# A change to a kernel

A Trainium2 kernel in raw Bass. Each change is traced through the code before it is run; then its result is given, and at the end why.

## The inputs

From the reference program:

~~~python
kernel_name = 'mk_gnn_preln_d4_gnn_r32_650ca6'
~~~

The reference program's inputs, by name, type and shape:

~~~text
x: float32 [3125, 128]
src: int32 [100000]
dst: int32 [100000]
L0_gnn_W1: float32 [128, 256]
L0_gnn_b1: float32 [256]
L0_gnn_W2: float32 [256, 128]
L0_gnn_b2: float32 [128]
L0_gnn_eps: float32 []
L1_gnn_W1: float32 [128, 128]
L1_gnn_b1: float32 [128]
L1_gnn_W2: float32 [128, 128]
L1_gnn_b2: float32 [128]
L2_gnn_W1: float32 [4, 128, 128]
L2_gnn_b1: float32 [4, 128]
L2_gnn_W2: float32 [4, 128, 128]
L2_gnn_b2: float32 [4, 128]
L2_gnn_gamma: float32 [4, 128]
L2_gnn_beta: float32 [4, 128]
L3_gnn_l1_w: float32 [3, 128, 128]
L3_gnn_l1_b: float32 [3, 128]
L3_gnn_bn_gamma: float32 [384]
L3_gnn_bn_beta: float32 [384]
L3_gnn_l2_w: float32 [3, 384, 128]
L3_gnn_l2_b: float32 [3, 128]
L3_gnn_fp_w: float32 [384, 128]
L3_gnn_fp_b: float32 [128]
~~~

## The kernel

This version passes the check below. Parts that the changes do not touch are left out, as marked.

~~~python
from contextlib import ExitStack
import concourse.bass as bass
from concourse import mybir
F32 = mybir.dt.float32
BF16 = mybir.dt.bfloat16
F16 = mybir.dt.float16
I32 = mybir.dt.int32
ALU = mybir.AluOpType
ACT = mybir.ActivationFunctionType
AX = mybir.AxisListType
P = 128
CH = 128
GC = 2
# ... lines 14 to 17 left out
GW = 20
EPS = 1e-5
PAD_SRC = -10000000
class Line:
# ... lines 22 to 26 left out
    def sync(self):
        self.eng.wait_ge(self.sem, self.off + self.n)
    def loop(self, times, per):
        start, off = self.n, self.off
        with self.eng.Fori(0, times) as i:
            self.off = off + i * per
            yield i
            assert self.n - start == per, (self.n - start, per)
        self.off, self.n = off, start + times * per
def divisor(n, most):
    return max(d for d in range(1, most + 1) if n % d == 0)
def build(nc, a, out):
# ... lines 39 to 41 left out
    PN = divisor(N, P)
    NT = N // PN
    assert NT % 4 == 1 and NT % 5 == 0
    NB = NT // 5
    BT = 5
    HT = (NT - 1) // 2
# ... lines 48 to 50 left out
    QG = divisor(G, P)
    KR = G // QG
    NCH = G * GC
    STEPS = G // (2 * HG)
    NTP = NT + NT % 2
    REST = WIN - 1
    KWP = NTP + REST * NT
    assert REST * NT <= 512 and KWP % 2 == 0 and NT * WIN < 2048
    AW = N + WIN
# ... lines 60 to 63 left out
    HC = HG * GC
    assert (2 * HC) % RING == 0 and HC >= RING + HG and HC % 2 == 0 and NCH % 2 == 0
    LAYERS = a["L2_gnn_W1"].shape[0]
    FW = P + 2
    X0 = P
# ... lines 69 to 74 stand in the diff
        def sb(name, shape, dt):
            return ctx.enter_context(nc.sbuf_tensor(name, shape, dt))
        def sem(name):
            return ctx.enter_context(nc.semaphore(name))
        def dram(name, shape, dt):
# ... lines 80 to 86 left out
        ADJ = sb("ADJ", [P, NT, AW], BF16)
        HPb = sb("HPb", [P, max(NT * 2 * FW, RING * OHW + 2 * HC * P + NT * GW, 8 * RW, 60 * P)], BF16)[:, :]
        XRf = sb("XRf", [P, max(NT * P, RW + SRW + KWP // 2 + 8 + P // 2 + GW * NT // 2 + FTW)], F32)[:, :]
        Zf = sb("Zf", [P, max(NT * P, 3 * NCH + (NCH + HC) // 2, 25 * P)], F32)[:, :]
        HP = HPb[:, 0:NT * 2 * FW].bitcast(F16).rearrange("p (t q f) -> p t q f", t=NT, q=2)
        XR = XRf[:, 0:NT * P].rearrange("p (t f) -> p t f", t=NT)
        Zn = Zf[:, 0:NT * P].rearrange("p (t f) -> p t f", t=NT)
        WB = sb("WB", [P, max(4 * P + 6 * NT, 3 * P + 18 * NT)], F32)
        STATS = WB[:, 3 * P:3 * P + 18 * NT].rearrange("p (q t c) -> p q t c", q=3, c=6)
        LNS = WB[:, 4 * P:4 * P + 6 * NT].rearrange("p (t c) -> p t c", c=6)
        BB = sb("BB", [P, P], F32)
        IDF = sb("IDF", [P, P], F32)
        IDB = sb("IDB", [P, P], BF16)
# ... lines 100 to 107 stand in the diff
        B_L0 = sb("B_L0", [P, 2], F32)
        B_L1 = sb("B_L1", [P, 1], F32)
        B_L2 = sb("B_L2", [P, 4, LAYERS], F32)
        B_L3 = sb("B_L3", [P, 4, 3], F32)
        Q_B1, Q_B2, Q_GA, Q_BE = range(4)
        R_B1, R_GA, R_BE, R_B2 = range(4)
        LOT = sb("LOT", [P, P], BF16)
        LOX = sb("LOX", [P, P], BF16)
        ROW = sb("ROW", [1, P], F32)
        PS = ctx.enter_context(nc.psum_tensor("PS", [P, 8, 512], F32))
# ... lines 118 to 124 left out
        DIL = small(NT)
# ... lines 126 to 128 left out
        RS = small(NT)
# ... lines 130 to 136 left out
        CF = small(1)
        BND = small(3)
        BNM = small(2)
# ... lines 140 to 147 left out
        HPf = HPb.bitcast(F32)
# ... lines 149 to 160 left out
        OHK = [HPb[:, k * OHW:k * OHW + KWP] for k in range(RING)]
        c0 = RING * OHW
        OHP = [HPb[:, c0 + k * HC * P:c0 + (k + 1) * HC * P].rearrange("p (n c) -> p n c", c=HC) for k in range(2)]
        OHG = [HPb[:, c0 + k * P:c0 + (k + 1) * P] for k in range(2)]
        c0 += 2 * HC * P
# ... lines 166 to 171 stand in the diff
        lo_d = dram("lo_d", [P, NT, AW], BF16)
        y_d = dram("y_d", [3, P, N], F32)
        q1_d = dram("q1_d", [NT, PN, P], F32)
        AG = [PS[:, 0, :], PS[:, 1, :]]
        TP, P1, P2, P3 = (PS[:, b, :] for b in (2, 3, 4, 5))
# ... lines 177 to 190 left out
        s_goh, s_gox, s_gline, s_glo = (sem("s_g" + n) for n in ("oh", "ox", "line", "lo"))
        s_lol, s_lox, s_lom, s_lod, s_loc = (sem("s_lo" + n) for n in "lxmdc")
# ... lines 193 to 195 left out
        ev = {p: {n: sem(f"{p}_{n}") for n in ("agg red hi hp " + more).split()}
              for p, more in PHASES.items()}
        s_ln = [[sem(f"ln{k}_{m}") for m in range(5)] for k in range(4)]
        s_soft, s_sc = sem("s_soft"), [sem(f"s_sc{m}") for m in range(6)]
        s_bn = {n: sem("bn_" + n) for n in ("var", "sd", "ab", "rel", "tr", "w")}
        s_wt, s_ones = sem("s_wt"), sem("s_ones")
        s_at = {n: sem("at_" + n) for n in ("tr", "act", "dve")}
# ... lines 203 to 442 left out
        def quick_build(role, e):
# ... lines 444 to 526 left out
            if role == "act":
# ... lines 528 to 534 left out
                with e.Fori(0, STEPS) as i:
                    for m in range(2 * HG):
# ... lines 537 to 542 left out
                        to = ADJ[0:PN, :, bass.ds(vals[g] + 1, REST)]
# ... lines 544 to 547 left out
        def general_build(role, e):
            KV = GW * NT
            ACC = PS[:, 0, 0:KV]
            if role == "dve":
# ... lines 552 to 562 left out
                for w in line.loop(GWN, 3):
# ... lines 564 to 573 left out
                    acc = ACC[0:PN].rearrange("p (d t) -> p t d", t=NT)
                    hi = ADJ[0:PN, :, bass.ds(w * GW, GW)]
# ... lines 576 to 579 left out
            if role == "pe":
                def product(w, c, k, first, last):
                    e.wait_ge(s_goh, (w * NCH + c + 1) * 2 + 2)
                    e.matmul(ACC, OHG[k], OHK[k][:, 0:KV], start=first, stop=last,
                             skip_group_check=True).then_inc(s_gox, 1)
# ... lines 585 to 598 left out
        def remainders(e):
            def bring(tiles0, count, turned):
                with e.Fori(0, count) as l:
                    with e.Fori(0, NT) as j:
                        with e.Fori(0, NT) as t:
                            e.wait_ge(s_lom, (tiles0 + l * NT + j) * NT + t + 1)
                            src = lo_d[0:PN, bass.ds(j, 1), bass.ds(t * PN, P)] if turned else \
                                lo_d[0:PN, bass.ds(t, 1), bass.ds(j * PN, P)]
                            e.dma_start(LOT[0:PN, :], src.rearrange("p o d -> p (o d)")).then_inc(s_lol, 16)
            e.wait_ge(s_glo, 16 * (GWN + 1))
            bring(0, 3 + LAYERS, False)
            e.wait_ge(s_lom, (3 + LAYERS) * NT * NT + 1)
            with e.Fori(0, NT) as t:
                with e.Fori(0, NT) as b:
                    m = t * NT + b
                    blk = lo_d[0:PN, bass.ds(t, 1), bass.ds(b * PN, PN)].rearrange("p o d -> p (o d)")
                    e.dma_start(LOX[0:PN, 0:PN], blk).then_inc(s_lod, 16)
                    e.wait_ge(s_loc, m + 1)
                    e.sem_inc(s_null, 1)
                    e.dma_start(blk, LOT[0:PN, 0:PN]).then_inc(s_lod, 16)
                    e.wait_ge(s_lod, (m + 1) * 32)
            bring((3 + LAYERS) * NT, 4, True)
        def layers(role, e, general):
# ... lines 622 to 629 left out
            lo_at = [0]
            if dve:
# ... lines 632 to 635 left out
                e.tensor_tensor(diag, diag, ones, ALU.add).then_inc(s_adj, 1)
                last = ADJ[0:PN, NT - 1, (NT - 1) * PN:NT * PN]
                e.tensor_tensor(last, last, IDB[0:PN, 0:PN], ALU.add).then_inc(s_adj, 1)
            def stats_of(j):
                return e.bn_stats(LNS[0:PN, bass.ds(j, 1), :].rearrange("p o c -> p (o c)"), tile_of(XR, j))
# ... lines 641 to 654 stand in the diff
                me, ve, mo, vo = (LNS[0:PN, :, c] for c in (1, 2, 4, 5))
                mean, var = MV[0:PN, :, 0], MV[0:PN, :, 1]
                line(e.tensor_tensor(mean, me, mo, ALU.add))
                line(e.tensor_tensor(TMP[0:PN], me, mo, ALU.subtract))
                line(e.tensor_tensor(var, ve, vo, ALU.add))
# ... lines 660 to 679 left out
                for b in range(NB + 1):
                    if b < NB:
                        for m in range(MINE):
                            j = b * BT + m
                            line(e.tensor_scalar(Zn[0:PN, j, :], XR[0:PN, j, :], RS[0:PN, j:j + 1],
                                                 NBI[0:PN, j:j + 1], ALU.mult, ALU.add))
                        line.sync()
# ... lines 687 to 693 stand in the diff
                e.wait_ge(stats, 1)
                e.activation(SDV[0:PN], MV[0:PN, :, 1], ACT.Sqrt, bias=EPSC[0:PN]).then_inc(sd, 1)
            def normalize_rest(k, ph):
                stats, sd, z, rs, za = s_ln[k]
                e.wait_ge(rs, 1)
                for b in range(NB):
                    for m in range(MINE, BT):
                        j = b * BT + m
                        e.activation(Zn[0:PN, j, :], XR[0:PN, j, :], ACT.Relu, bias=NBI[0:PN, j:j + 1],
# ... lines 703 to 709 stand in the diff
                if act:
                    deviation(k)
                    normalize_rest(k, ph)
            def split(ph, wait_z):
# ... lines 714 to 724 stand in the diff
                line.sync()
                line(e.tensor_tensor(TMP[0:PN], v, hi, ALU.subtract))
                line.sync()
                line(e.tensor_scalar(lo, TMP[0:PN], LOW, None, ALU.mult))
                line.sync()
            def tiles(ph, base, post, per=None):
                if per:
                    loop = line.loop(HT, 2 * per)
                    for i in loop:
                        for k in range(2):
                            post(i * 2 + k, k, base + i * 2 + k + 1)
                else:
                    with e.Fori(0, HT) as i:
# ... lines 738 to 768 stand in the diff
                            lhs = ADJ[0:PN, t, bass.ds(j * PN, P)]
                        mm = e.matmul(AG[k][:, 0:2 * width], lhs, HP[0:PN, t, :, 0:width], start=(t == 0),
                                      stop=(t == NT - 1), skip_group_check=general)
                    if general:
                        with e.Fori(0, NT) as t:
                            m = (lo0 + base + j) * NT + t
                            e.wait_ge(s_lol, (m + 1) * 16)
                            mm = e.matmul(AG[k][:, 0:2 * width], LOT[0:PN, :],
                                          HP[0:PN, bass.ds(t, 1), :, 0:width].rearrange("p o q f -> p (o q) f"),
                                          start=False, stop=True, skip_group_check=True)
                            mm.then_inc(s_lom, 1)
                        e.wait_ge(s_lom, (lo0 + base + j + 1) * NT + 1)
                        e.sem_inc(E_["agg"], 1)
                    else:
# ... lines 783 to 792 stand in the diff
                    stages(NT - 1, 0, base + NT, q)
            def tile_of(X, j):
                return X[0:PN, bass.ds(j, 1), :].rearrange("p o f -> p (o f)")
            def parts_sum(E_, k, n, to, width=P, scale=None, factor=1.0, plus=None):
                done(E_["agg"], n)
                step, width = width, min(width, to.shape[1])
                to = to[:, 0:width]
                hi, lo = AG[k][0:PN, 0:width], AG[k][0:PN, step:step + width]
# ... lines 801 to 815 left out
            def z_of(j):
                return Zf[0:PN, bass.ds(j * P, P)]
            s0w, s1w = ST[0:PN, 0, :], ST[0:PN, 1, :]
            s0, s1 = s0w[:, 0:P], s1w[:, 0:P]
            E0 = ev["L0"]
# ... lines 821 to 827 stand in the diff
                line(e.memset(HP[0:PN, :, 0, X0], 1.0))
                line(e.memset(HP[0:PN, :, 1, X0], 0.0))
                line.sync()
                e.sem_inc(s_ones, 1)
# ... lines 832 to 836 left out
            if dve:
                def post(j, k, n):
                    line(e.tensor_scalar(s1, z_of(j), EPSL[0:PN], None, ALU.mult))
                    line.sync()
                    done(E0["tr"], n - 1)
                    done(E0["agg"], n)
                    line(e.tensor_copy(DEG[0:PN, bass.ds(j, 1)], AG[k][0:PN, X0:X0 + 1]))
                    parts_sum(E0, k, n, s0, X0 + 1, plus=s1).then_inc(E0["red"], 1)
                def late(j, k, n):
                    done(E0["d2"], n)
                    done(E0["red"], n if isinstance(j, int) else n + 1)
                    line(e.tensor_tensor(s1, P2[0:PN, 0:P], BB[0:PN, :], ALU.add))
                    line.sync()
                    line(e.tensor_scalar(z_of(j), s1, 0.0, None, ALU.max))
                    line.sync()
                    e.tensor_reduce(MX[0:PN, bass.ds(j, 1)], z_of(j), AX.X, ALU.max, negate=True)\
                     .then_inc(E0["z"], 1)
                    line(e.tensor_tensor(tile_of(XR, j), tile_of(XR, j), z_of(j), ALU.add))
                    line.sync()
                    line(stats_of(j))
                paired(0, post, late, 3, 4)
                line.sync()
            if act:
                e.wait_ge(s_w, 16 * N_CONST)
                def post(j, k, n):
                    done(E0["tr"], n)
                    e.copy(SF[:, 0, 0:PN], TP[:, 0:PN]).then_inc(E0["cf"], 1)
                    done(E0["d1"], n)
                    done(E0["d2"], n - 1)
                    for m in range(2):
                        e.activation(SG[:, m, 0:PN], P1[:, m * P:m * P + PN], ACT.Relu, bias=B_L0[:, m:m + 1])\
                         .then_inc(E0["rg"], 1)
                def late(j, k, n):
                    done(E0["z"], n)
                    e.wait_ge(E0["ex"], n)
                    settle()
                    e.activation(SF[0:PN, 1, :], z_of(j), ACT.Exp, bias=MX[0:PN, bass.ds(j, 1)],
                                 accum_out=SE[0:PN, bass.ds(j, 1)]).then_inc(E0["ex"], 1)
                paired(0, post, late)
            if pe:
                def stages(j, k, n, q):
# ... lines 878 to 880 left out
                    if q == 1:
                        done(E0["cf"], n)
                        for m in range(2):
                            mm = e.matmul(P1[:, m * P:m * P + PN], WB[:, m * P:(m + 1) * P], SF[:, 0, 0:PN],
                                          start=True, stop=True)
                        mm.then_inc(E0["d1"], 1)
                    if q == 2:
                        done(E0["rg"], n * 2)
                        done(E0["z"], n - 1)
                        for m in range(2):
                            mm = e.matmul(P2[0:PN, 0:P], SG[:, m, 0:PN], WB[:, (2 + m) * P:(3 + m) * P],
                                          start=(m == 0), stop=(m == 1))
                        mm.then_inc(E0["d2"], 1)
                def first():
# ... lines 895 to 924 left out
            if dve:
                def post(j, k, n):
                    done(E1["tr"], n - 1)
                    parts_sum(E1, k, n, s0, P, (di(j), di(j))).then_inc(E1["red"], 1)
                def late(j, k, n):
                    done(E1["d2"], n)
                    e.tensor_scalar(z_of(j), P2[0:PN, 0:P], di(j), None, ALU.mult).then_inc(E1["z"], 1)
                paired(0, post, late, 1, 0)
            if act:
                def post(j, k, n):
                    done(E1["tr"], n)
                    e.copy(SF[:, 0, 0:PN], TP[:, 0:PN]).then_inc(E1["cf"], 1)
                    done(E1["d1"], n)
                    done(E1["d2"], n - 1)
                    e.activation(SG[:, 0, 0:PN], P1[:, 0:PN], ACT.Relu, bias=B_L1[:, :]).then_inc(E1["rg"], 1)
                tiles("L1a", 0, post)
            if pe:
                def stages(j, k, n, q):
# ... lines 943 to 949 left out
                    if q == 2:
                        done(E1["rg"], n)
                        done(E1["z"], n - 1)
                        e.matmul(P2[0:PN, 0:P], SG[:, 0, 0:PN], WL1[:, 1], start=True, stop=True)\
                         .then_inc(E1["d2"], 1)
                aggregate("L1a", 0, P, False, 0, stages, lambda: e.wait_ge(s_sc[4], 1))
# ... lines 956 to 958 left out
            if dve:
                def post(j, k, n):
                    parts_sum(E1b, k, n, s1, P, (di(j), di(j))).then_inc(E1b["red"], 1)
                    done(E1b["red"], n)
                    xj = tile_of(XR, j)
                    line(e.tensor_tensor(s0, s1, INV[0:PN], ALU.mult))
                    line(e.tensor_tensor(xj, xj, WL1[0:PN, 2], ALU.add))
                    line.sync()
                    line(e.tensor_tensor(xj, xj, s0, ALU.add))
                    line.sync()
                    line(stats_of(j))
# ... lines 970 to 974 left out
            E2 = ev["L2"]
            layer_norm(2, "L2")
            if sp:
                done(E0["d2"], NT)
                with e.Fori(0, LAYERS) as l:
                    done(s_bn["w"], l)
                    e.dma_start(WB[:, 0:P], a["L2_gnn_W1"][bass.ds(l, 1)].rearrange("o p n -> (o p) n"))\
                     .then_inc(s_wt, 16)
                    e.dma_start(WB[:, P:2 * P], a["L2_gnn_W2"][bass.ds(l, 1)].rearrange("o p n -> (o p) n"))\
                     .then_inc(s_wt, 16)
            def bias2(q, l):
                return B_L2[:, q, bass.ds(l, 1)]
            def zc_of(j):
                return Zf[:, bass.ds(j * PN, PN)]
            def turned_block(b):
                return RB[b % 2][0:PN, 0:BT * P].rearrange("p (t f) -> p t f", f=P)
            if dve:
# ... lines 992 to 994 left out
                line(e.scalar_tensor_tensor(out=SDV[:, 0:LAYERS], in0=SDV[:, 0:LAYERS], scalar=N ** 0.5,
                                            in1=RS[:, 0:LAYERS], op0=ALU.mult, op1=ALU.add))
                line.sync()
                line(e.tensor_scalar(SDV[:, 0:LAYERS], SDV[:, 0:LAYERS], 1 / TOP, 1e-30, ALU.mult, ALU.max))
# ... lines 999 to 1024 stand in the diff
                    line(e.reciprocal(BNR, BNS))
                    line.sync()
                    line(e.tensor_tensor(BNA[:, 0:1], BNR, bias2(Q_GA, l), ALU.mult))
                    line.sync()
# ... lines 1029 to 1039 left out
                    for b in range(NB):
                        n = (l + 1) * NB + b + 1
                        if last:
                            e.wait_ge(s_bn["tr"], n - NB)
                            xb = XR[0:PN, b * BT:(b + 1) * BT, :]
                            line(e.tensor_tensor(xb, xb, turned_block(b), ALU.add))
                            line.sync()
                            e.sem_inc(E2["hp"], 1)
# ... lines 1048 to 1066 stand in the diff
                    def relu(b):
                        zb = Zf[:, b * BT * PN:(b + 1) * BT * PN]
                        e.activation(zb, zb, ACT.Relu, bias=BNB[:, 0:1], scale=BNA[:, 0:1]).then_inc(s_bn["rel"], 1)
                    relu(0)
                    for b in range(NB):
                        if b + 1 < NB:
# ... lines 1073 to 1096 stand in the diff
                        if b >= 2:
                            done(E2["hp"], (l + 1) * NB + b - 1)
                        for m in range(BT):
                            c = (b * BT + m) * PN
# ... lines 1101 to 1173 stand in the diff
            Q1T = [HPf[:, (27 + k) * P:(28 + k) * P] for k in range(2)]
            L2R = Zf[:, 0:9 * P].rearrange("p (j g n) -> p j g n", j=3, g=3)
            L2T = Zf[:, 9 * P:18 * P].rearrange("p (j g n) -> p j g n", j=3, g=3)
            BBR, FP, FB = Zf[:, 18 * P:21 * P], Zf[:, 21 * P:24 * P], Zf[:, 24 * P:25 * P]
            VZ, CZ = Zf[:, 0:9 * P], BBR
            VA, BR, CA = Zf[:, 9 * P:15 * P], Zf[:, 15 * P:18 * P], Zf[:, 21 * P:23 * P]
# ... lines 1180 to 1186 stand in the diff
                e.dma_start(BB[0:1, :], a["L3_gnn_l1_b"][1:2]).then_inc(s_wt, 16)
                def post(j, k, n):
                    e.wait_ge(E3["z"], n * 2 + 1)
                    e.dma_start(y_d[1][:, bass.ds(j * PN, PN)], SG[:, 0, 0:PN]).then_inc(s_y, 16)
                    e.dma_start(y_d[0][:, bass.ds(j * PN, PN)], SG[:, 1, 0:PN]).then_inc(s_y, 16)
                tiles("L3a", 0, post)
                e.wait_ge(E3["d1"], NT + 1)
                e.dma_start(BB[0:1, :], a["L3_gnn_l1_b"][2:3]).then_inc(s_wt, 16)
# ... lines 1195 to 1201 left out
                def post(j, k, n):
                    e.wait_ge(E3b["z"], n + 1)
                    e.dma_start(y_d[2][:, bass.ds(j * PN, PN)], SG[:, 0, 0:PN]).then_inc(s_y, 16)
                tiles("L3b", 0, post)
            wt0 = 32 * LAYERS
            def mix_dve(E_, first):
                yb = 0 if first else 32 * NT
                def early(j, k, n):
# ... lines 1210 to 1215 left out
                    e.sem_inc(E_["red"], 1)
# ... lines 1217 to 1221 left out
                def late(j, k, n):
# ... lines 1223 to 1232 left out
                    for r, src, bias, q in outs:
                        e.bn_stats(STATS[:, q, bass.ds(j, 1), :].rearrange("p o c -> p (o c)"), SG[:, r, 0:PN])\
                         .then_inc(E_["z"], 1)
                return early, late, 5 if first else 2, 2 if first else 1
            def mix_act(E_, first):
                def post(j, k, n):
                    done(E_["tr"], n)
                    done(E_["d1"], n - 1)
                    e.copy(SF[:, 0, 0:PN], TP[:, 0:PN]).then_inc(E_["cf"], 1)
                    if first:
                        e.copy(SF[:, 1, 0:PN], TP[:, P:P + PN]).then_inc(E_["cf"], 1)
                    e.copy(ROW[0:1, 0:PN], TP[0:1, 2 * P:2 * P + PN]).then_inc(E_["cf"], 1)
                return post
            def mix_pe(E_, first, wq):
                per = 3 if first else 2
                def stages(j, k, n, q):
                    if q == 0:
# ... lines 1250 to 1253 left out
                        e.matmul(TP[0:1, 2 * P:2 * P + PN], s0w[:, X0:X0 + 1], IDF[0:PN, 0:PN], start=True, stop=True)\
                         .then_inc(E_["tr"], 1)
                    if q == 2:
# ... lines 1257 to 1259 left out
                        mm = e.matmul(P1[:, 0:PN], BB[0:1, :], ROW[0:1, 0:PN], start=False, stop=True)
                        if first:
                            mm = e.matmul(P1[:, P:P + PN], WB[:, 0:P], SF[:, 1, 0:PN], start=True, stop=True)
                        mm.then_inc(E_["d1"], 1)
                return stages
# ... lines 1265 to 1280 stand in the diff
            split("L3b", lambda: done(E3["z"], 2 * NT))
            if dve:
                line(e.tensor_copy(MX[0:PN], TMP[0:PN]))
                line.sync()
                extra_column(MX[0:PN])
# ... lines 1286 to 1289 left out
            if pe:
                def first():
                    e.wait_ge(s_rt, 2)
                    e.wait_ge(s_wt, wt0 + 48)
                def turn_weights():
                    e.wait_ge(s_vw, 80)
                    for j in range(3):
                        for g in range(3):
                            mm = e.transpose(PS[:, 4 + j, g * P:(g + 1) * P], L2R[:, j, g, :], IDF[:, :])
                        mm.then_inc(s_vt, 1)
# ... lines 1300 to 1309 left out
            if act:
                for j in range(3):
                    e.wait_ge(s_vt, j + 1)
                    line(e.copy(L2T[:, j].rearrange("p g n -> p (g n)"), PS[:, 4 + j, 0:3 * P]))
                    line(e.activation(BBR[:, j * P:(j + 1) * P], IDF[:, :], ACT.Identity,
                                      bias=B_L3[:, R_B2, j:j + 1], scale=0.0))
                    line.sync()
                    e.sem_inc(s_vc, 1)
                for j in range(3):
                    e.wait_ge(s_vm, j + 1)
                    bank = (7, 4, 5)[j]
                    e.copy(VZ.rearrange("p (g j n) -> p g j n", g=3, j=3)[:, :, j, :],
                           PS[:, bank, 0:3 * P].rearrange("p (g n) -> p g n", g=3)).then_inc(s_vv, 1)
                    e.copy(CZ[:, j * P:(j + 1) * P], PS[:, bank, 3 * P:4 * P]).then_inc(s_vv, 1)
            if dve:
# ... lines 1325 to 1366 left out
                scale = CA[:, 0:P].rearrange("p (o n) -> p o n", o=1).broadcast_to([P, 2, P])
# ... lines 1368 to 1408 left out
                def post(j, k, n):
                    e.wait_ge(s_yl[k], (j - k) * 4 + 16)
                    for q in range(3):
                        yt = YT[k][:, q, 0:PN]
                        ins = e.activation(yt, yt, ACT.Relu, bias=BNB[:, q:q + 1], scale=BNA[:, q:q + 1])
                        ins.then_inc(s_vr, 1)
# ... lines 1415 to 1423 left out
                def post(j, k, n):
                    e.wait_ge(s_vr, n * 3 + 1)
                    e.wait_ge(s_vd, n)
                    for q in range(3):
                        mm = e.matmul((P1, P2)[k % 2][0:PN, 0:3 * P], YT[k][:, q, 0:PN], VW[:, q * 3 * P:(q + 1) * 3 * P],
                                      start=(q == 0), stop=(q == 2))
                    mm.then_inc(s_vq, 1)
# ... lines 1431 to 1453 left out
                def post(j, k, n):
                    done(Ec["z"], n - 1)
                    e.dma_start(SG[0:PN, 0, :], q1_d[bass.ds(j, 1)].rearrange("o p f -> (o p) f"))\
                     .then_inc(s_q1l, 16)
                tiles("L3c", 0, post)
                def post(j, k, n):
                    done(Ed["z"], n)
                    e.dma_start(out[bass.ds(j * PN, PN)], s1).then_inc(s_out, 16)
# ... lines 1462 to 1464 left out
                def post(j, k, n):
                    line(parts_sum(Ec, k, n, s1))
                    line.sync()
                    e.sem_inc(Ec["red"], 1)
                    e.wait_ge(s_q1l, n * 16 + 1)
                    line(e.scalar_tensor_tensor(out=s0, in0=s1, scalar=di(j), in1=SG[0:PN, 0, :], op0=ALU.mult,
                                                op1=ALU.add))
                    line.sync()
                    line(e.tensor_scalar(z_of(j), s0, di(j), LOW, ALU.mult, ALU.mult))
                    line.sync()
                    e.sem_inc(Ec["z"], 1)
# ... lines 1476 to 1481 left out
                def post(j, k, n):
                    line(parts_sum(Ed, k, n, s0))
                    line.sync()
                    e.sem_inc(Ed["red"], 1)
                    e.wait_ge(s_out, (n - 1) * 16 + 1)
                    line(e.scalar_tensor_tensor(out=s1, in0=s0, scalar=di(j), in1=INV[0:PN], op0=ALU.mult,
                                                op1=ALU.mult))
                    line.sync()
                    line(e.tensor_tensor(s1, s1, tile_of(XR, j), ALU.add))
                    line.sync()
                    e.sem_inc(Ed["z"], 1)
# ... lines 1493 to 1533 left out
~~~

## The check

Each version is built for the chip and then run in the instruction-level simulator with its race detector on. The run must end, and the outputs must be finite and agree with the reference within bounds. A version can fail by a data race, a semaphore race, a deadlock, NaN or inf, wrong values, a read of memory that it has not written, or a refusal by the build. The simulator fills memory that was never written with NaN and refuses most reads of bytes that still belong to an earlier tile.

## Change 1, to the kernel above

~~~diff
--- before.py
+++ after.py
@@ -69,6 +69,15 @@
     LOW = 2048.0
     TOP = 16384.0
     SPREAD = 32.0
+    SPANS, j0 = [], 0
+    while j0 < NT:
+        left = NT - j0
+        n = 4 if left > 5 else (left + 1) // 2 if left > 2 else left
+        SPANS.append((j0, n))
+        j0 += n
+    NC = len(SPANS)
+    TURN = ((0, 8, "act"), (8, 8, "dve"), (16, 8, "act"), (24, 1, "dve"))
+    assert NT == 25
     assert (E + N) * P ** 0.5 / SPREAD < 60000
     ctx = ExitStack()
     with ctx:
@@ -100,8 +109,9 @@
         WL1 = sb("WL1", [P, 3, P], F32)
         INV = sb("INV", [P, P], F32)
         ST = sb("ST", [P, 2, FW], F32)
-        SF = sb("SF", [P, 2, P], F32)
-        SG = sb("SG", [P, 2, P], F32)
+        SFG = sb("SFG", [P, 4, P], F32)
+        SF, SG = SFG[:, 0:2, :], SFG[:, 2:4, :]
+        HID = SFG[:, :, :].rearrange("p q n -> p (q n)")[:, 0:4 * PN]
         SMW = 12 * NT + 24
         SM = sb("SM", [P, SMW], F32)
         FL = sb("FL", [P, 4], I32)
@@ -166,6 +176,7 @@
         LOB = HPb[:, c0:c0 + NT * GW].rearrange("p (t d) -> p t d", t=NT)
         KT, PT, KGT = (Zf[:, k * NCH:(k + 1) * NCH] for k in range(3))
         PTH = Zf[:, 3 * NCH:3 * NCH + (NCH + HC) // 2].bitcast(F16)
+        GAT = HPf[:, NT * FW:NT * FW + 4 * PN]
         XIN = HPf[:, 0:NT * P].rearrange("p (t f) -> p t f", t=NT)
         IOC = XRf[:, RW:RW + HC * P // 2].bitcast(F16).rearrange("p (n c) -> p n c", c=HC)
         base_d = dram("base_d", [G + 1], I32)
@@ -641,14 +652,17 @@
             def block(b):
                 t = slice(b * BT, (b + 1) * BT) if isinstance(b, int) else bass.ds(b * BT, BT)
                 return Zn[0:PN, t, :], HP[0:PN, t, 0, 0:P], HP[0:PN, t, 1, 0:P]
-            def high_part(E_, b, z=None):
+            ONE_SUM = ("L2",)
+            def high_part(ph, b, z=None):
                 zb, hi, lo = block(b)
-                e.activation(hi, zb if z is None else z, ACT.Copy, scale=1 / LOW).then_inc(E_["hi"], 1)
-            def low_part(E_, b, n, z=None):
-                done(E_["hi"], n)
+                e.activation(hi, zb if z is None else z, ACT.Copy, scale=1.0 if ph in ONE_SUM else 1 / LOW)\
+                 .then_inc(ev[ph]["hi"], 1)
+            def low_part(ph, b, n, z=None):
+                done(ev[ph]["hi"], n)
                 zb, hi, lo = block(b)
-                e.scalar_tensor_tensor(out=lo, in0=hi, scalar=-LOW, in1=zb if z is None else z,
-                                       op0=ALU.mult, op1=ALU.add).then_inc(E_["hp"], 1)
+                e.scalar_tensor_tensor(out=lo, in0=hi, scalar=-1.0 if ph in ONE_SUM else -LOW,
+                                       in1=zb if z is None else z, op0=ALU.mult, op1=ALU.add)\
+                 .then_inc(ev[ph]["hp"], 1)
             MINE = 3
             def normalize(k, weight=None, ph=None):
                 stats, sd, z, rs, za = s_ln[k]
@@ -687,7 +701,7 @@
                         zb = Zn[0:PN, b * BT:b * BT + MINE, :]
                         e.tensor_scalar(zb, zb, 0.0, None, ALU.max).then_inc(z, 1)
                     if b and ph:
-                        low_part(ev[ph], b - 1, b)
+                        low_part(ph, b - 1, b)
                 e.wait_ge(z, NB)
             def deviation(k):
                 stats, sd, z, rs, za = s_ln[k]
@@ -703,7 +717,7 @@
                                      scale=RS[0:PN, j:j + 1]).then_inc(za, 1)
                     e.wait_ge(za, (b + 1) * (BT - MINE))
                     e.wait_ge(z, b + 1)
-                    high_part(ev[ph], b)
+                    high_part(ph, b)
             def layer_norm(k, ph, weight=None):
                 if dve:
                     normalize(k, weight, ph)
@@ -714,11 +728,11 @@
                 if act:
                     wait_z()
                     for b in range(NB):
-                        high_part(ev[ph], b)
+                        high_part(ph, b)
                 if dve:
                     wait_z()
                     for b in range(NB):
-                        low_part(ev[ph], b, b + 1)
+                        low_part(ph, b, b + 1)
             def extra_column(v):
                 hi, lo = HP[0:PN, :, 0, X0], HP[0:PN, :, 1, X0]
                 line(e.tensor_copy(hi, v))
@@ -738,31 +752,50 @@
                         for k in range(2):
                             post(i * 2 + k, k, base + i * 2 + k + 1)
                 post(NT - 1, 0, base + NT)
-            def paired(base, early, late, per_early=0, per_late=0):
+            def paired(base, early, late, per_early=0, per_late=0, row=None):
                 def turns(i):
                     for k in range(2):
                         j = i * 2 + k
                         early(j + 1, 1 - k, base + j + 2)
                         late(j, k, base + j + 1)
+                        if row and (not isinstance(j, int) or j + 4 < NT):
+                            row(j + 4)
+                if row:
+                    row(2)
                 early(0, 0, base + 1)
-                if per_early or per_late:
+                if row:
+                    row(3)
+                    for i in line.loop(HT - 2, 2 * (per_early + per_late)):
+                        turns(i)
+                    turns(HT - 2)
+                    turns(HT - 1)
+                elif per_early or per_late:
                     for i in line.loop(HT, 2 * (per_early + per_late)):
                         turns(i)
                 else:
                     with e.Fori(0, HT) as i:
                         turns(i)
                 late(NT - 1, 0, base + NT)
-            def aggregate(ph, base, width, turned, hp_base, stages, first_wait, q0=9, q1=14, closing=None):
+            def aggregate(ph, base, width, turned, hp_base, stages, first_wait, q0=9, q1=14, closing=None, turning=None):
                 E_ = ev[ph]
                 spots = {NT * q0 // 20: 0, NT * q1 // 20: 1, NT - 1: 2}
                 lo0 = lo_at[0]
                 def one(j, k, n, late, first=False):
                     done(E_["red"], n - 2 if not first else base)
+                    row = None
+                    if turning and (not isinstance(j, int) or j + 2 < NT):
+                        row = j + 2
+                    if turning:
+                        e.wait_ge(s_at["act"], j * 2 + 2)
+                        e.wait_ge(s_at["dve"], j * 2 + 2)
                     for t in range(NT):
                         if first and t % BT == 0:
                             done(E_["hp"], hp_base + t // BT + 1)
                         if late is not None and t in spots:
                             stages(*late, spots[t])
+                        if row is not None and t in (2, 10):
+                            turning(row, t // 5)
+                            turning(row, t // 5 + 1)
                         if turned:
                             lhs = ADJ[0:PN, bass.ds(j, 1), t * PN:t * PN + P].rearrange("p o d -> p (o d)")
                         else:
@@ -783,10 +816,17 @@
                         mm.then_inc(E_["agg"], 1)
                 first_wait()
                 one(0, 0, base + 1, None, True)
-                with e.Fori(0, (NT - 1) // 4) as i:
-                    for k in range(4):
-                        j = i * 4 + k
+                def turns(i, per):
+                    for k in range(per):
+                        j = i * per + k
                         one(j + 1, (k + 1) % 2, base + j + 2, (j, k % 2, base + j + 1))
+                if turning:
+                    with e.Fori(0, HT - 1) as i:
+                        turns(i, 2)
+                    turns(HT - 1, 2)
+                else:
+                    with e.Fori(0, (NT - 1) // 4) as i:
+                        turns(i, 4)
                 if closing:
                     closing()
                 for q in range(3):
@@ -821,7 +861,7 @@
             if dve:
                 e.wait_ge(s_w, 16 * N_CONST)
                 line(e.tensor_scalar(EPSL, EPS0, 1 / LOW, None, ALU.mult))
-                line(e.memset(CF, 1.0))
+                line(e.memset(CF, 1 / LOW))
                 e.wait_ge(s_xg if general else s_x, 16)
                 line(e.tensor_copy(XR[0:PN], XIN[0:PN]))
                 line.sync()
@@ -999,26 +1039,26 @@
                 line.sync()
                 line(e.reciprocal(RS[:, 0:LAYERS], SDV[:, 0:LAYERS]))
                 line.sync()
-                line(e.tensor_scalar(RS[:, 0:LAYERS], RS[:, 0:LAYERS], LOW, None, ALU.mult))
-                line.sync()
+            def span(v, c):
+                j0, n = SPANS[c]
+                return v[:, j0 * PN:(j0 + n) * PN]
+            def first_of(v, c):
+                return v[:, 0:SPANS[c][1] * PN]
             def layer2(l, last):
-                base = l * NT
+                base = l * NC
                 if dve:
                     done(E2["hp"], (l + 1) * NB)
                     settle()
-                    def post(j, k, n):
-                        done(E2["tr"], n - 1)
-                        parts_sum(E2, k, n, s0).then_inc(E2["red"], 1)
-                    def late(j, k, n):
+                    for c in range(NC):
+                        n = base + c + 1
                         done(E2["d2"], n)
-                        e.tensor_scalar(zc_of(j), P2[:, 0:PN], bias2(Q_B2, l), None, ALU.add)\
+                        e.tensor_scalar(span(Zf, c), first_of(P2, c), bias2(Q_B2, l), None, ALU.add)\
                          .then_inc(E2["z"], 1)
                         done(E2["z"], n)
-                        line(e.bn_stats(STATS[:, 0, bass.ds(j, 1), :].rearrange("p o c -> p (o c)"), zc_of(j)))
-                        line.sync()
-                    paired(base, post, late, 1, 1)
+                        line(e.bn_stats(STATS[:, 0, c, :], span(Zf, c)))
+                    line.sync()
                     settle()
-                    line(e.bn_aggr(BNM, STATS[:, 0, :, :].rearrange("p t c -> p (t c)")))
+                    line(e.bn_aggr(BNM, STATS[:, 0, 0:NC, :].rearrange("p t c -> p (t c)")))
                     line.sync()
                     e.sem_inc(s_bn["var"], 1)
                     e.wait_ge(s_bn["sd"], l + 1)
@@ -1048,19 +1088,21 @@
                             for m in range(BT):
                                 line(stats_of(b * BT + m))
                         else:
-                            low_part(E2, b, n, turned_block(b))
+                            low_part("L2", b, n, turned_block(b))
                     if last:
                         line.sync()
                 if act:
-                    def post(j, k, n):
-                        done(E2["tr"], n)
-                        e.activation(SF[:, 0, 0:PN], TP[:, 0:PN], ACT.Copy, scale=CF).then_inc(E2["cf"], 1)
+                    for c in range(NC):
+                        n = base + c + 1
+                        done(E2["agg"], n)
+                        done(E2["d1"], n - 1)
+                        e.activation(first_of(GAT, c), first_of(AG[c % 2], c), ACT.Copy, scale=CF)\
+                         .then_inc(E2["red"], 1)
                         done(E2["d1"], n)
                         done(E2["d2"], n - 1)
                         settle()
-                        e.activation(SG[:, 0, 0:PN], P1[:, 0:PN], ACT.Relu, bias=bias2(Q_B1, l))\
+                        e.activation(first_of(HID, c), first_of(P1, c), ACT.Relu, bias=bias2(Q_B1, l))\
                          .then_inc(E2["rg"], 1)
-                    tiles("L2", base, post)
                     e.wait_ge(s_bn["var"], l + 1)
                     e.activation(BNS, BNM[:, 1:2], ACT.Sqrt, bias=EPSC).then_inc(s_bn["sd"], 1)
                     e.wait_ge(s_bn["ab"], l + 1)
@@ -1073,24 +1115,51 @@
                             relu(b + 1)
                         if not last:
                             e.wait_ge(s_bn["tr"], l * NB + b + 1)
-                            high_part(E2, b, turned_block(b))
+                            high_part("L2", b, turned_block(b))
                 if pe:
-                    def stages(j, k, n, q):
-                        if q == 0:
-                            done(E2["red"], n)
-                            e.transpose(TP[:, 0:PN], s0, IDF[0:PN, 0:PN]).then_inc(E2["tr"], 1)
-                        if q == 1:
-                            done(E2["cf"], n)
-                            e.matmul(P1[:, 0:PN], WB[:, 0:P], SF[:, 0, 0:PN], start=True, stop=True)\
-                             .then_inc(E2["d1"], 1)
-                        if q == 2:
-                            done(E2["rg"], n)
-                            done(E2["z"], n - 1)
-                            e.matmul(P2[:, 0:PN], WB[:, P:2 * P], SG[:, 0, 0:PN], start=True, stop=True)\
-                             .then_inc(E2["d2"], 1)
-                    aggregate("L2", base, P, False, l * NB, stages,
-                              lambda: e.wait_ge(s_wt, (l + 1) * 32))
-                    e.wait_ge(E2["d2"], (l + 1) * NT + 1)
+                    def hidden(c):
+                        done(E2["red"], base + c + 1)
+                        e.matmul(first_of(P1, c), WB[:, 0:P], first_of(GAT, c), start=True, stop=True)\
+                         .then_inc(E2["d1"], 1)
+                    def outputs(c):
+                        done(E2["rg"], base + c + 1)
+                        done(E2["z"], base + c)
+                        e.matmul(first_of(P2, c), WB[:, P:2 * P], first_of(HID, c), start=True, stop=True)\
+                         .then_inc(E2["d2"], 1)
+                    e.wait_ge(s_wt, (l + 1) * 32)
+                    for c, (j0, nt) in enumerate(SPANS):
+                        acc = first_of(AG[c % 2], c)
+                        if c >= 2:
+                            done(E2["red"], base + c - 1)
+                        for t in range(NT):
+                            if c == 0 and t % BT == 0:
+                                done(E2["hp"], l * NB + t // BT + 1)
+                            if c and t == 5:
+                                hidden(c - 1)
+                            if c and t == 11:
+                                outputs(c - 1)
+                            for q in range(2):
+                                mm = e.matmul(acc, HP[0:PN, t, q, 0:P], ADJ[0:PN, t, j0 * PN:(j0 + nt) * PN],
+                                              start=(t + q == 0), stop=(t == NT - 1 and q == 1),
+                                              skip_group_check=general)
+                        if general:
+                            lo0 = lo_at[0] + l * NT
+                            for j in range(j0, j0 + nt):
+                                with e.Fori(0, NT) as t:
+                                    e.wait_ge(s_lol, ((lo0 + j) * NT + t + 1) * 16)
+                                    for q in range(2):
+                                        mm = e.matmul(acc[:, (j - j0) * PN:(j - j0 + 1) * PN],
+                                                      HP[0:PN, bass.ds(t, 1), q, 0:P].rearrange("p o f -> p (o f)"),
+                                                      LOT[0:PN, 0:PN], start=False, stop=(q == 1),
+                                                      skip_group_check=True)
+                                    mm.then_inc(s_lom, 1)
+                            e.wait_ge(s_lom, (lo0 + j0 + nt) * NT + 1)
+                            e.sem_inc(E2["agg"], 1)
+                        else:
+                            mm.then_inc(E2["agg"], 1)
+                    hidden(NC - 1)
+                    outputs(NC - 1)
+                    e.wait_ge(E2["d2"], (l + 1) * NC + 1)
                     e.sem_inc(s_bn["w"], 1)
                     for b in range(NB):
                         e.wait_ge(s_bn["rel"], l * NB + b + 1)
@@ -1101,73 +1170,59 @@
                             mm = e.transpose(RB[b % 2][0:PN, m * P:(m + 1) * P], Zf[:, c:c + PN], IDF[:, :])
                         mm.then_inc(s_bn["tr"], 1)
             if dve:
-                for l in line.loop(LAYERS - 1, 2 * NT + 8):
+                for l in line.loop(LAYERS - 1, NC + 8):
                     layer2(l, False)
             elif act or pe:
                 with e.Fori(0, LAYERS - 1) as l:
                     layer2(l, False)
             layer2(LAYERS - 1, True)
             lo_at[0] += NT * LAYERS
-            TB = [(q * NT // 4, (q + 1) * NT // 4) for q in range(4)]
-            banks = [PS[:, q, :].bitcast(BF16) for q in range(8)]
-            PB = P
+            bank0 = PS[:, 0, :].bitcast(BF16)
             if general and pe:
                 with e.Fori(0, NT * NT) as m:
                     e.wait_ge(s_lod, m * 32 + 16)
-                    e.transpose(banks[0][0:PN, 0:PN], LOX[0:PN, 0:PN], IDB[0:PN, 0:PN]).then_inc(s_lox, 1)
+                    e.transpose(bank0[0:PN, 0:PN], LOX[0:PN, 0:PN], IDB[0:PN, 0:PN]).then_inc(s_lox, 1)
             if general and dve:
                 with e.Fori(0, NT * NT) as m:
                     e.wait_ge(s_lox, m + 1)
-                    e.tensor_copy(LOT[0:PN, 0:PN], banks[0][0:PN, 0:PN]).then_inc(s_loc, 1)
+                    e.tensor_copy(LOT[0:PN, 0:PN], bank0[0:PN, 0:PN]).then_inc(s_loc, 1)
             if general and pe:
                 e.wait_ge(s_loc, NT * NT)
-            ALONE = min(4, (NT - 1) // 2 * 2)
-            def turn_row(t, k, wait):
-                for q, (b0, b1) in enumerate(TB):
-                    if wait == "first":
-                        e.wait_ge(s_at["act"], (t - 2) * 4 + q + 1)
-                    if wait == "shared":
-                        if q % 2:
-                            e.wait_ge(s_at["dve"], (t - 2 - ALONE) * 2 + q // 2 + 1)
-                        else:
-                            e.wait_ge(s_at["act"], ALONE * 4 + (t - 2 - ALONE) * 2 + q // 2 + 1)
-                    for b in range(b0, b1):
-                        mm = e.transpose(banks[k * 4 + q][0:PN, (b - b0) * PB:(b - b0) * PB + PN],
-                                         ADJ[0:PN, bass.ds(t, 1), b * PN:(b + 1) * PN]
-                                         .rearrange("p o d -> p (o d)"), IDB[0:PN, 0:PN])
-                    mm.then_inc(s_at["tr"], 1)
-            def copy_row(t, k, mine):
-                for q in mine:
-                    b0, b1 = TB[q]
-                    e.wait_ge(s_at["tr"], t * 4 + q + 1)
-                    to = ADJ[0:PN, bass.ds(t, 1), b0 * PN:b1 * PN].rearrange("p o (b d) -> p (o b) d", d=PN)
-                    fr = banks[k * 4 + q][0:PN, 0:(b1 - b0) * PB].rearrange("p (b d) -> p b d", d=PB)[:, :, 0:PN]
-                    (e.tensor_copy if dve else e.copy)(to, fr).then_inc(s_at["dve" if dve else "act"], 1)
-            def rows(t0, t1, do):
-                if t1 > t0:
-                    with e.Fori(t0 // 2, t1 // 2) as i:
-                        for k in range(2):
-                            do(i * 2 + k, k)
+            def turned_in(part):
+                b0, n, _ = TURN[part]
+                q = 4 + 2 * (part % 2)
+                if n < 4:
+                    return PS[0:PN, q, 0:n * PN]
+                return PS[0:PN, q:q + n // 4, 0:4 * PN]
+            def turn_part(r, part, first=False):
+                b0, n, who = TURN[part]
+                if not first:
+                    e.wait_ge(s_at[who], r * 2 + part // 2)
+                for m in range(n):
+                    b = b0 + m
+                    mm = e.matmul(PS[:, 4 + 2 * (part % 2) + m // 4, m % 4 * PN:(m % 4 + 1) * PN],
+                                  ADJ[0:PN, bass.ds(r, 1), b * PN:b * PN + P].rearrange("p o d -> p (o d)"),
+                                  IDB[0:PN, 0:PN], start=True, stop=True)
+                mm.then_inc(s_at["tr"], 1)
+            def copy_row(r, alone=False):
+                for part in (range(4) if alone else (1, 3) if dve else (0, 2)):
+                    b0, n, who = TURN[part]
+                    e.wait_ge(s_at["tr"], r * 4 + part + 1)
+                    to = ADJ[0:PN, bass.ds(r, 1), b0 * PN:(b0 + n) * PN].rearrange("p o d -> p (o d)")
+                    if n > 4:
+                        to = to.rearrange("p (q d) -> p q d", d=4 * PN)
+                    (e.tensor_copy if dve else e.copy)(to, turned_in(part)).then_inc(s_at[who], 1)
             if pe:
-                turn_row(0, 0, None)
                 done(E2["hp"], (LAYERS + 1) * NB)
-                turn_row(1, 1, None)
-                mid = min(ALONE + 2, NT - 1)
-                rows(2, mid, lambda t, k: turn_row(t, k, "first"))
-                rows(mid, NT - 1, lambda t, k: turn_row(t, k, "shared"))
-                turn_row(NT - 1, 0, "shared" if NT - 1 >= ALONE + 2 else "first")
-            if dve:
-                normalize(3, DIL[0:PN])
-                rows(ALONE, NT - 1, lambda t, k: copy_row(t, k, (1, 3)))
-                copy_row(NT - 1, 0, (1, 3))
-                for b in range(NB):
-                    low_part(ev["L3a"], b, b + 1)
+                turn_part(0, 0, True)
+                turn_part(0, 1, True)
+                for r, part in ((0, 2), (0, 3), (1, 0), (1, 1), (1, 2), (1, 3)):
+                    turn_part(r, part)
             if act:
-                deviation(3)
-                rows(0, ALONE, lambda t, k: copy_row(t, k, range(4)))
-                rows(ALONE, NT - 1, lambda t, k: copy_row(t, k, (0, 2)))
-                copy_row(NT - 1, 0, (0, 2))
-                normalize_rest(3, "L3a")
+                copy_row(0, True)
+            layer_norm(3, "L3a", DIL[0:PN])
+            if act:
+                copy_row(1, True)
             VW = HPf[:, 0:9 * P]
             CB = HPf[:, 12 * P:15 * P]
             YT = [HPf[:, (15 + 3 * k) * P:(18 + 3 * k) * P].rearrange("p (q n) -> p q n", q=3) for k in range(4)]
@@ -1180,7 +1235,7 @@
             Y = lambda q: y_d[q]
             E3, E3b = ev["L3a"], ev["L3b"]
             if sp:
-                done(E2["d2"], NT * LAYERS)
+                done(E2["d2"], NC * LAYERS)
                 e.dma_start(WB[:, 0:3 * P].rearrange("p (q n) -> p q n", q=3),
                             a["L3_gnn_l1_w"].rearrange("q p n -> p q n")).then_inc(s_wt, 16)
                 e.wait_ge(s_ln[3][0], 1)
@@ -1265,16 +1320,22 @@
             if dve:
                 extra_column(DI[0:PN])
                 e.sem_inc(s_rt, 1)
-                paired(0, *mix_dve(E3, True))
+                paired(0, *mix_dve(E3, True), copy_row)
             if act:
-                tiles("L3a", 0, mix_act(E3, True))
+                post = mix_act(E3, True)
+                copy_row(2)
+                with e.Fori(0, HT - 1) as i:
+                    for k in range(2):
+                        copy_row(i * 2 + k + 3)
+                        post(i * 2 + k, k, i * 2 + k + 1)
+                for j in range(2 * (HT - 1), NT):
+                    post(j, j % 2, j + 1)
             if pe:
                 def first():
-                    e.wait_ge(s_at["act"], 2 * NT + 2 * ALONE)
-                    e.wait_ge(s_at["dve"], 2 * (NT - ALONE))
                     e.wait_ge(s_rt, 1)
                     e.wait_ge(s_wt, wt0 + 32)
-                aggregate("L3a", 0, X0 + 1, True, 0, mix_pe(E3, True, 1), first, 12, 16)
+                aggregate("L3a", 0, X0 + 1, True, 0, mix_pe(E3, True, 1), first, 12, 16,
+                          turning=turn_part)
             lo_at[0] += NT
             if dve:
                 done(E3["z"], 2 * NT)
~~~

### Trace

1. Hunks in order.
 - New `SPANS`, `NC`, `TURN` and the assert `NT == 25`.
 - `SF` and `SG` become views of one `SFG`; `HID` is its flat view. `GAT` sits in `HPf` behind HP.
 - `high_part`/`low_part` take a phase name and use scale 1 for L2.
 - `paired` gains `row`; `aggregate` gains `turning` and waits on `s_at`.
 - `CF` starts at 1/LOW, and the RS multiplication by LOW goes.
 - `layer2` aggregates feature-major in spans: banks AG 0/1, P1, P2; semaphores agg, red, d1, rg, d2, z.
 - The row turning uses matmuls into banks 4 to 7, with rows 2 to 24 turned inside L3a.
 - The sp count becomes `NC * LAYERS`.

2. Sizes. `left` runs 25, 21, 17, 13, 9, 5, 2, so spans are 4,4,4,4,4,3,2 and NC=7. PN is at most 128, so a span is at most 512 fp32, one bank. GAT ends at most at 25·130+512=3762 fp32; HPb holds at least 60·128 bf16=3840 fp32. HP itself ends at 3250, so GAT is disjoint from it. SFG equals the old SF plus SG. No space problem.

3. Scale. Is `CF = 1/LOW` wrong for the first layer? L3c writes `z_of(j)` with an explicit factor LOW, and `extra_column`/`split` hold v as hi + lo/LOW, so Zn carries LOW times the true value. With scale 1, hi+lo is LOW·z and the sum times 1/LOW is the true one. A layer-norm value is at most about sqrt(128)·2048, near 23200, inside fp16. Later layers drop LOW from RS, giving values bounded by TOP=16384; the old sum was already true/SDV, so an unchanged per-layer CF still fits. The line setting CF later is left out. The scales agree.

4. L2 product. `HP[0:PN, t, q, 0:P]` stationary and ADJ columns moving give out[f, d] = sum of HP[s,f]·ADJ[s,d], the transpose of the old result, as the removed transpose made it. `start` is set only at t=q=0. P1 and P2 matmuls between them go to other banks, so by the Trainium skill's PSUM page their bit clears do not touch the open group.

5. L2 handshakes, with done(s,n) meaning n increments past the base.
 - c=0: PE fills bank 0 behind hp. c=1: bank 1; t=5 hidden(0) waits red 1; t=11 outputs(0) waits rg 1.
 - c=2: bank 0 again waits red base+1, the ACT copy of span 0.
 - ACT rewrites GAT only after d1 n-1, and HID after d2 n-1. P1 is rewritten by hidden(c) after outputs(c-1) waited rg for c-1, so its reader is finished. P2 waits z base+c.
 - c=6: bank 0 waits red base+5, span 4. Then hidden(6), outputs(6), and d2 (l+1)·7+1.
 ACT at span c needs hidden(c), in PE's span c+1, which needs only red(c); no cycle. At a layer change PE has waited every red itself.

6. DVE: Zf spans are overwritten after hp (l+1)·NB, hence after all splits and turns were read. Each bn_stats waits its own z. Line counts: one bn_stats per span, so NC+8 replaces 2·NT+8, whose 2·NT were parts_sum and bn_stats. `bn_aggr` gets seven unequal groups; columns 0 and 3 of each record are not among the moments `normalize` uses, consistent with counts. The skill does not say how it weights; the odd/even halves already had room to differ.

7. `general`: `lo0 + j` and t follow the order of `bring`; s_lom is raised 25 per tile, as the old loop did. The moving operand is `LOT[0:PN, 0:PN]`, fully loaded. Agg is raised after the final s_lom wait. It agrees.

8. Turn banks. For row r: part 0 (banks 4,5) waits act ≥ 2r, the copy of part 2 of row r-1; part 2 waits act ≥ 2r+1, part 0 of its own row. Part 1 waits dve ≥ 2r and part 3 waits 2r+1, likewise. Before the first, `done(E2["hp"], (LAYERS+1) * NB)` retires readers of RB. Output is fp32 [128, PN], m%4·PN+PN ≤ 512, one bank each. Copies read [PN, 2, 4·PN] fp32 to bf16, exact.

9. Overlap: a stationary slice is 128 wide, so block 7 also reads the head of block 8. Could a copy have changed it? Block 8 is written only after `tr` of part 1, and the TensorE page says matmuls complete in program order. Block 24 reads past N into the pad; the turned aggregate reads the same span of each row, and those values reach only partitions from PN upward, never copied. Closed.

10. Who raises `s_at["dve"]`? ACT for rows 0 and 1 (`alone`), DVE from row 2. DVE's first copy waits tr ≥ 10, posted after `turn_part(2, 1)` waited dve ≥ 4, all of ACT's. The two increment sources are ordered.

11. L3a loops. PE turns row j+2 at t=2 and t=10 of one(j): one(0) gives 2; one(22), the last trip (i=10,k=1), gives 24; 23 and 24 give none. DVE: row 2, early(0), row 3, then ten trips copy 4 to 23, `turns(10)` copies 24. ACT: 2, then 3 to 24 in 11 trips with posts 0 to 21, then posts 22 to 24. All cover 2..24 once.

12. Deadlock? one(1) at t=10 needs act ≥ 7 and dve ≥ 7: ACT does copy_row(3) before post(0), and DVE reaches row(3) after early(0), which needs agg 1 only. one(2) at t=10 needs DVE in row(4), after early(1) and late(0); the last stage of tile 0 sits in one(1) at t=24, earlier. Middle trips repeat this. The row-1 copy by ACT follows its layer norm, which feeds hp independently. No cycle.

13. Layer norm 3 now runs with ph inside `normalize`: low_part(b-1) waits hi b, and high_part waits z, as in L2. HP's L2 readers are behind d2. DVE's `late` with integer j in the last four tiles meets left-out lines; red there follows a `line.sync()`.

14. Forecast. The riskiest access is the turn banks 4 to 7 being reused during L3a; `e.wait_ge(s_at[who], r * 2 + part // 2)` closes it. Left over are the unseen CF write and the bn_aggr weighting, neither with a shown fault. The version is expected to pass.

Verdict before the run: it passes the check (chance of passing: 77 in 100).

### Result

The version passed the check.

## Why change 1 passed

A near version deadlocked:

~~~text
DeadlockException: Deadlock detected!
simulate(): machine quiescent with 56 timeline(s) still parked — deadlock:
  core 0 I-1598: parked on SemWait { wait: SyncWait { sync_type: semaphore, id: 231, ant_name: Some("at_tr"), wait_mode: sem_ge_imm, wait_value: Some(5), wait_reg: None }, receive_overhead_ns: 8 }
  core 0 I-20780: parked on SemWait { wait: SyncWait { sync_type: semaphore, id: 172, ant_name: Some("L3a_hi"), wait_mode: sem_ge_imm, wait_value: Some(2), wait_reg: None }, receive_overhead_ns: 7 }
[cut]
~~~

From that version to this one:

~~~diff
--- before.py
+++ after.py
@@ -719,12 +719,9 @@
                     e.wait_ge(z, b + 1)
                     high_part(ph, b)
-            def layer_norm(k, ph, weight=None, between=None):
+            def layer_norm(k, ph, weight=None):
                 if dve:
                     normalize(k, weight, ph)
                 if act:
                     deviation(k)
-                if between and (act or dve):
-                    between()
-                if act:
                     normalize_rest(k, ph)
             def split(ph, wait_z):
@@ -1208,6 +1205,6 @@
                                   IDB[0:PN, 0:PN], start=True, stop=True)
                 mm.then_inc(s_at["tr"], 1)
-            def copy_row(r):
-                for part in ((1, 3) if dve else (0, 2)):
+            def copy_row(r, alone=False):
+                for part in (range(4) if alone else (1, 3) if dve else (0, 2)):
                     b0, n, who = TURN[part]
                     e.wait_ge(s_at["tr"], r * 4 + part + 1)
@@ -1222,5 +1219,9 @@
                 for r, part in ((0, 2), (0, 3), (1, 0), (1, 1), (1, 2), (1, 3)):
                     turn_part(r, part)
-            layer_norm(3, "L3a", DIL[0:PN], (lambda: (copy_row(0), copy_row(1))))
+            if act:
+                copy_row(0, True)
+            layer_norm(3, "L3a", DIL[0:PN])
+            if act:
+                copy_row(1, True)
             VW = HPf[:, 0:9 * P]
             CB = HPf[:, 12 * P:15 * P]
~~~

The easiest place to break is the start of turning. PE queues `turn_part` for rows 0 and 1, and part 3 of row 0 waits `s_at["dve"]` ≥ 1, the copy of part 1.

In the near version DVE made that copy after `normalize`, inside which `low_part` waits for ACT's `high_part`. ACT called both copies before `normalize_rest`, where `high_part` stands. The message fits: `at_tr` ≥ 5 is ACT at row 1, part 0 (1·4+0+1), and `L3a_hi` ≥ 2 is likely DVE's first `low_part`. With DVE stopped, part 3 of row 0 cannot be issued, so `at_tr` stays at 3. PE's own wait is likely in the cut part.

In the passing version `copy_row(0, True)` makes ACT copy all four parts and raise both counters. ACT then needs only `at_tr` 1 to 4, which PE supplies without DVE's copies. `normalize_rest` follows, so DVE gets its `hi`. Row 1 is copied by ACT after that, and DVE's own copies begin with row 2 in `paired`.

The rule comes from the code: each engine runs its queue in order, so a wait must not stand ahead of the work that feeds it through another engine.

The trace in hindsight. The forecast was right. Steps 10 and 12 decided it: ACT raises both counters for rows 0 and 1, and its row-1 copy follows the layer norm. They never ran row 0 against DVE's wait on `hi`, the order that the near version broke. Step 14 did name the wait in that cycle.

False: step 13, "integer j in the last four tiles". `turns(HT - 2)`, `turns(HT - 1)` and the closing call give `late` integer j 20 to 24, five tiles. Step 8's "Copies read [PN, 2, 4·PN]" is also too wide: part 3 has n = 1, so `turned_in` gives its copy [PN, PN].

Step 3 (later CF), step 12 (`early` needing agg only) and step 13 (`red` after a sync) rested on left-out lines; step 6's weighting was a guess. The pass shows that no fault came of them in the simulator, not what the left-out lines say; the chip was not run.

To carry over. When a change shares copies between two engines around a phase in which they already wait on each other, list each queue in order and check that no copy wait that depends on the other engine's copy stands ahead of the work that the other engine needs before that copy.
